# A change to a kernel

A Trainium2 kernel in raw Bass. Each change is traced through the code before it is run; then its result is given, and at the end why.

## The inputs

The reference program's inputs, by name, type and shape:

~~~text
x: float32 [16, 256, 256]
cond_1024: float32 [16, 256]
fside_BxS_0: float32 [16, 256]
mask_BxS_bk0: bool [16, 256]
L0_cond_ada_w: float32 [256, 1536]
L0_cond_ada_b: float32 [1536]
L0_cond_ssm_w1: float32 [256, 256]
L0_cond_ssm_b1: float32 [256]
L0_cond_ssm_w2: float32 [256, 256]
L0_cond_ssm_b2: float32 [256]
L0_cond_ff_w1: float32 [256, 512]
L0_cond_ff_b1: float32 [512]
L0_cond_ff_w2: float32 [512, 256]
L0_cond_ff_b2: float32 [256]
L1_cond_W_mod: float32 [256, 1536]
L1_cond_b_mod: float32 [1536]
L1_cond_W_qkv: float32 [256, 3072]
L1_cond_W_out: float32 [1024, 256]
L1_cond_b_out: float32 [256]
L1_cond_W1: float32 [256, 1024]
L1_cond_b1: float32 [1024]
L1_cond_W2: float32 [1024, 256]
L1_cond_b2: float32 [256]
L2_cond_ada_w: float32 [256, 768]
L2_cond_ada_b: float32 [768]
L2_cond_ssm_w1: float32 [256, 256]
L2_cond_ssm_b1: float32 [256]
L2_cond_ssm_w2: float32 [256, 256]
L2_cond_ssm_b2: float32 [256]
L2_cond_bwd_w1: float32 [256, 256]
L2_cond_bwd_b1: float32 [256]
L2_cond_bwd_w2: float32 [256, 256]
L2_cond_bwd_b2: float32 [256]
L2_cond_ffada_w: float32 [256, 768]
L2_cond_ffada_b: float32 [768]
L2_cond_ff_w1: float32 [256, 512]
L2_cond_ff_b1: float32 [512]
L2_cond_ff_w2: float32 [512, 256]
L2_cond_ff_b2: float32 [256]
L3_cond_Wq: float32 [256, 256]
L3_cond_bq: float32 [256]
L3_cond_Wk: float32 [256, 256]
L3_cond_bk: float32 [256]
L3_cond_Wv: float32 [256, 256]
L3_cond_bv: float32 [256]
L3_cond_W1: float32 [256, 1024]
L3_cond_b1: float32 [1024]
L3_cond_W2: float32 [1024, 256]
L3_cond_b2: float32 [256]
L3_cond_Wc: float32 [512, 1536]
L3_cond_bc: float32 [1536]
L3_cond_ln1_g: float32 [256]
L3_cond_ln1_b: float32 [256]
L3_cond_ln2_g: float32 [256]
L3_cond_ln2_b: float32 [256]
~~~

## The kernel

This version passes the check below. Parts that the changes do not touch are left out, as marked.

~~~python
from contextlib import ExitStack
import concourse.bass as bass
from concourse import mybir
ALU = mybir.AluOpType
ACT = mybir.ActivationFunctionType
F32 = mybir.dt.float32
F32R = mybir.dt.float32r
I32 = mybir.dt.int32
U8 = mybir.dt.uint8
AX_X = mybir.AxisListType.X
P = 128
BATCH, SEQ, D = 16, 256, 256
TPB = SEQ // P
DC = D // P
ROWW = TPB * D
HEADS, DH = 16, 64
INNER = HEADS * DH
PAIRS = HEADS // 2
GB = 2
GROUPS = BATCH // GB
GW = GB * SEQ
NPH = 8
L1_ATTN, L2_SSM, L3_ATTN, L3_FF = 2, 4, 6, 7
HID = {0: 256, 1: 512, 3: 1024, 4: 512, 5: 512, 7: 1024}
ACTF = {0: ACT.Gelu, 1: ACT.Gelu_apprx_tanh, 3: ACT.Gelu, 4: ACT.Gelu, 5: ACT.Gelu_apprx_tanh, 7: ACT.Gelu}
EPS = [1e-6, 1e-6, 1e-5, 1e-5, 1e-6, 1e-6, 1e-5, 1e-5]
def bass_cond_blocks(nc, t, out):
# ... lines 28 to 42 left out
    SLICES = [1] + [GROUPS if p - 1 in HID else BATCH for p in range(1, NPH)]
# ... lines 44 to 55 left out
    VEC_SRC, BIAS_AT, LN_AT = [], {}, {}
    def vec_rows(src):
        at = sum(v.shape[0] // P for v in VEC_SRC)
        VEC_SRC.append(src)
        return at
    for p, names in BIASES.items():
        BIAS_AT[p] = [vec_rows(t[n]) for n in names][0]
    for j in range(2):
        for v in "gb":
            LN_AT[v, j] = vec_rows(t[f"L3_cond_ln{j + 1}_{v}"])
# ... lines 66 to 73 left out
    with ctx:
        def sb(name, shape, dt=F32, scope=ctx):
            return scope.enter_context(nc.sbuf_tensor(name, shape, dt))
        def sem(name):
            return ctx.enter_context(nc.semaphore(name))
        x = sb("x", [P, BATCH * ROWW])
        stage = sb("stage", [P, 1024])
        mod = sb("mod", [P, NPH, 2, DC, BATCH])
        vecs = sb("vecs", [P, NVEC])
        ident = sb("ident", [P, P])
        maski = sb("maski", [P, BATCH * TPB], I32)
        spacer = sb("spacer", [P, 8])
        mcur = sb("mcur", [P, GB, TPB], I32)
        stats = [sb(f"stats{j}", [P, TPB, 6]) for j in range(GB)]
        meanvar = [sb(f"meanvar{j}", [P, TPB, 2]) for j in range(GB)]
        vareps = [sb(f"vareps{j}", [P, TPB]) for j in range(GB)]
        rstd = [sb(f"rstd{j}", [P, TPB]) for j in range(GB)]
        mhalf = sb("mhalf", [P, TPB])
        xn = [sb(f"xn{j}", [P, ROWW]) for j in range(GB)]
        nf = [sb(f"nf{j}", [P, ROWW]) for j in range(GB)]
        pro = ExitStack()
        kcs = [t[w].shape[0] // P for w, _, _ in ADA]
        widths = [t[w].shape[1] for w, _, _ in ADA]
        adaw = [sb("adaw0", [P, kcs[0], widths[0]], scope=pro)]
        condrows = sb("condrows", [3 * NC, P], scope=pro)
        mask8 = sb("mask8", [3 * NC, P], U8, scope=pro)
        vecrows = sb("vecrows", [NVEC, P], scope=pro)
        pro.close()
        ffn = ExitStack()
        nT = [[sb(f"nT{k}_{i}", [P, DC, GW], F32R, ffn) for k in ("hi", "lo")] for i in range(2)]
        HRING = 4
        hf = [sb(f"hf{i}", [P, GW], scope=ffn) for i in range(HRING)]
        hh = [sb(f"hh{i}", [P, GW], F32R, ffn) for i in range(HRING)]
        hl = [sb(f"hl{i}", [P, GW], F32R, ffn) for i in range(HRING)]
        xb = sb("xb", [P, GB, ROWW], scope=ffn)
        upd = sb("upd", [P, GB, ROWW], scope=ffn)
        act2 = sb("act2", [P, GB, ROWW], scope=ffn)
        gates = sb("gates", [P, 2 * GB, 2 * D], scope=ffn)
# ... lines 112 to 121 stand in the diff
        axb = sb("axb", [P, ROWW], scope=att)
        aupd = sb("aupd", [P, ROWW], scope=att)
        agate = sb("agate", [P, 2 * D], scope=att)
        smax = [sb(f"smax{i}", [P, TPB], scope=att) for i in range(2)]
        nmax = [sb(f"nmax{i}", [P, TPB], scope=att) for i in range(2)]
        rsum = [sb(f"rsum{i}", [P, TPB], scope=att) for i in range(2)]
        rinv = [sb(f"rinv{i}", [P, TPB], scope=att) for i in range(2)]
        front_a, front_b = DC * HID[0] + HID[0] // P * D, DC * HID[1] + HID[1] // P * D
        def weight_tile(name, words, front, others):
            scope = ExitStack()
            sb(f"{name}_front", [P, front], scope=scope)
            made = [sb(n, shape, scope=scope) for n, shape in others]
            scope.close()
            return sb(name, [P, words], F32R), made
        wahi, m = weight_tile("WAhi", 8192, front_a, [(f"adaw{n}", [P, kcs[n], widths[n]]) for n in (1, 2, 3)])
        adaw += m
        walo, m = weight_tile("WAlo", 8192, front_a, [("adaw4", [P, kcs[4], widths[4]])])
        adaw += m
        wbhi, (crow, gbrow) = weight_tile("WBhi", 4096, front_b,
                                          [("crow", [BATCH, 6 * D]),
                                           ("gbrow", [BATCH, 2 * D])])
        wblo, (abrow, b2row) = weight_tile("WBlo", 4096, front_b,
                                           [("abrow", [BATCH, 6 * D]),
                                            ("b2row", [BATCH, 2 * D])])
        WA, WB = [wahi, walo], [wbhi, wblo]
        bwdrow = sb("bwdrow", [BATCH, D])
        condT = sb("condT", [P, 2, BATCH, DC])
        siluT = sb("siluT", [P, BATCH, DC])
        gain = sb("gain", [P, 2, DC, BATCH])
        be = sb("be", [P, 2, DC, BATCH])
        bank = [ctx.enter_context(nc.psum_tensor(f"bank{i}", [P, 512], F32)) for i in range(8)]
        T_BANKS = [bank[7], bank[6]]
        C_BANK = bank[6]
        def w_tiles(p):
            W = WA if p % 2 == 0 else WB
            n1 = DC * W1_COLS[p]
            v1 = [w[:, 0:n1].rearrange("p (k m) -> p k m", k=DC) for w in W]
            if not W2_CHUNKS[p]:
                return v1, None
            v2 = [w[:, n1:n1 + W2_CHUNKS[p] * D].rearrange("p (k m) -> p k m", m=D) for w in W]
            return v1, v2
        pro_loads = sem("pro_loads"); x_loaded = sem("x_loaded"); mask_rows = sem("mask_rows"); cond_tp = sem("cond_tp"); cond_cols = sem("cond_cols")
        consts = sem("consts"); ident_zero = sem("ident_zero"); silu_ready = sem("silu_ready"); x_rest = sem("x_rest"); x_mid = sem("x_mid"); cond_loaded = sem("cond_loaded")
        c_loaded = sem("c_loaded"); c_mm = sem("c_mm"); c_done = sem("c_done"); c_stored = sem("c_stored")
        c_step = sem("c_step"); ada_loaded = [sem(f"ada_loaded{m}") for m in range(len(ADA))]
        w_loaded = sem("w_loaded"); w_hi = sem("w_hi"); w_lo = sem("w_lo")
        phase_end = sem("phase_end")
        gate_loaded = [sem(f"gate_loaded{i}") for i in range(2 * GB)]
        ln_stats_s = sem("ln_stats"); ln_mv = sem("ln_mv"); ln_ve = sem("ln_ve"); ln_rstd = sem("ln_rstd")
        ln_xn = sem("ln_xn"); ln_tp = sem("ln_tp"); ln_nf = sem("ln_nf"); ln_lo = sem("ln_lo")
        u_mm = sem("u_mm"); h_act = sem("h_act"); h_lo = sem("h_lo")
# ... lines 173 to 179 stand in the diff
        prob_ready = sem("prob_ready"); prob_ready1 = sem("prob_ready1"); pt_mm = sem("pt_mm"); pt_hi = sem("pt_hi")
        pt_lo = sem("pt_lo"); pv_mm = sem("pv_mm"); o_hi = sem("o_hi"); o_lo = sem("o_lo")
        out_mm = sem("out_mm"); ay_taken = sem("ay_taken"); axb_ready = sem("axb_ready")
        aupd_ready = sem("aupd_ready"); ax_new = sem("ax_new"); agate_loaded = sem("agate_loaded")
        b_q = sem("b_q"); b_k = sem("b_k"); b_v = sem("b_v")
        q_hi = sem("q_hi"); q_lo = sem("q_lo"); k_hi = sem("k_hi"); k_lo = sem("k_lo")
        ENGINES = 4
        def end_phase(eng, p, signs=True):
            if signs:
                eng.drain().then_inc(phase_end, 1)
            ends = 1 + sum(not chained(q + 1) for q in range(p + 1))
            eng.wait_ge(phase_end, ENGINES * ends)
        def xs(b):
            return x[:, bass.ds(b * ROWW, ROWW)]
        def split3(pe, dst, lhs, rhs, start, stop):
            pe.matmul(dst, lhs[1], rhs[0], start=start, stop=False, skip_group_check=True)
            pe.matmul(dst, lhs[0], rhs[1], start=False, stop=False, skip_group_check=True)
            return pe.matmul(dst, lhs[0], rhs[0], start=False, stop=stop, skip_group_check=True)
        def slice_views(p, s):
            n, at, views = SLICES[p], 0, []
            for w, which, k0, m0 in PARTS[p]:
                kc, m = w.shape[0] // P, w.shape[1]
                ms = m // n
                src = w.rearrange("(k p) m -> p k m", p=P)[:, :, bass.ds(s * ms, ms)]
                st = stage[:, at:at + kc * ms].rearrange("p (k m) -> p k m", k=kc)
                tiles = w_tiles(p)[0 if which == "w1" else 1]
                hi, lo = (v[:, k0:k0 + kc, bass.ds(s * ms + m0, ms)] for v in tiles)
                views.append((src, st, hi, lo))
                at += kc * ms
            return views
        def weights_load(sp, p, s):
            if p < NPH:
                if p > 0:
                    sp.wait_ge(w_lo, SLICE_BASE[p] + s)
                for src, st, _, _ in slice_views(p, s):
                    sp.dma_start(st, src).then_inc(w_loaded, 16)
        def weights_hi(dve, p, s):
            if p < NPH:
                views = slice_views(p, s)
                dve.wait_ge(w_loaded, LOAD_BASE[p] + 16 * len(views) * (s + 1))
                if p == L1_ATTN:
                    n = min(max(INNER - s * (3 * INNER // SLICES[p]), 0), 3 * INNER // SLICES[p])
                    if n:
                        st = views[0][1]
                        dve.tensor_scalar(st[:, :, 0:n], st[:, :, 0:n], float(DH) ** -0.5, None, ALU.mult
                                          ).then_inc(q_scaled, 1)
                        dve.wait_ge(q_scaled, s + 1)
                for _, st, hi, _ in views:
                    last = dve.tensor_copy(hi, st)
                last.then_inc(w_hi, 1)
        def weights_lo(pool, p, s):
            if p < NPH:
                pool.wait_ge(w_hi, SLICE_BASE[p] + s + 1)
                for _, st, hi, lo in slice_views(p, s):
                    last = pool.tensor_tensor(lo, st, hi.bitcast(F32), ALU.subtract)
# ... lines 235 to 238 left out
        def ln_stats(dve, p, b, j):
# ... lines 240 to 246 left out
            for k in range(TPB):
                last = dve.bn_stats(stats[j][:, k, :], x[:, bass.ds(b * ROWW + k * D, D)])
# ... lines 249 to 257 left out
            dve.tensor_scalar(vareps[j][:, :], meanvar[j][:, :, 1], EPS[p], None, ALU.add).then_inc(ln_ve, 1)
# ... lines 259 to 261 left out
        def ln_norm(dve, p, b, j):
# ... lines 263 to 266 left out
            for k in range(TPB):
                last = dve.tensor_scalar(xn[j][:, k * D:(k + 1) * D], x[:, bass.ds(b * ROWW + k * D, D)],
                                         meanvar[j][:, k, 0:1], rstd[j][:, k:k + 1], ALU.subtract, ALU.mult)
# ... lines 270 to 287 left out
        def ln_transpose(pe, p, b, j):
# ... lines 289 to 295 left out
            for c in range(DC):
                for k in range(TPB):
                    last = pe.transpose(T[:, c * SEQ + k * P:c * SEQ + (k + 1) * P],
                                        xn[j][:, k * D + c * P:k * D + (c + 1) * P], ident[:, :])
            last.then_inc(ln_tp, 1)
        def ln_modulate(act, p, b, j, hi, parts=range(DC)):
# ... lines 302 to 306 left out
            for c in parts:
                for dst in (nf[j][:, c * SEQ:(c + 1) * SEQ], hi[c]):
                    last = act.activation(dst, T[:, c * SEQ:(c + 1) * SEQ], ACT.Identity,
# ... lines 310 to 313 left out
        def ln_rest(dve, p, b, j, hi, lo):
            dve.wait_ge(ln_nf, p * BATCH + b + 1)
            dve.tensor_tensor(lo, nf[j][:, :].rearrange("p (c r) -> p c r", c=DC), hi.bitcast(F32),
                              ALU.subtract).then_inc(ln_lo, 1)
# ... lines 318 to 320 left out
        STEPS = []
        for m in range(len(ADA)):
            STEPS += [("rows", m, at, min(512, widths[m] - at)) for at in range(0, widths[m], 512)]
# ... lines 324 to 331 left out
        def cond_step_tensor(pe, k):
            kind, m, at, w = STEPS[k]
            B = c_bank(k)
            if k >= FIRST - 1:
                pe.wait_ge(c_done, k)
            if kind == "rows":
                if at == 0:
# ... lines 339 to 343 left out
                for c in range(kcs[m]):
                    last = pe.matmul(B[0:BATCH, 0:w], src[c], adaw[m][:, c, at:at + w],
                                     start=c == 0, stop=c == kcs[m] - 1)
            else:
                for n, p in enumerate(PHASES_OF[m]):
# ... lines 349 to 356 left out
        def cond_step_vector(dve, k):
# ... lines 358 to 361 left out
            kind, m, at, w = STEPS[k]
            dve.wait_ge(c_mm, k + 1)
            if kind == "rows":
                if at == 0:
# ... lines 366 to 368 left out
                dve.tensor_tensor(crow[:, at:at + w], c_bank(k)[0:BATCH, 0:w], abrow[:, at:at + w], ALU.add
# ... lines 370 to 372 left out
            if L2_SSM in PHASES_OF[m]:
                then(dve.tensor_tensor(b2row[:, 0:D], b2row[:, 0:D], bwdrow[:, :], ALU.add))
            for n, p in enumerate(PHASES_OF[m]):
# ... lines 376 to 385 left out
                dve.tensor_scalar(one, turned[:, n, 0, :, :], 1.0, None, ALU.add)
                last = dve.tensor_copy(sh, turned[:, n, 1, :, :])
                if block3:
                    then(last)
                    for c in range(DC):
                        g, b = (vecs[:, LN_AT[v, j] + c:LN_AT[v, j] + c + 1] for v in "gb")
                        dve.tensor_scalar(mod[:, p, 0, c, :], gain[:, j, c, :], g, None, ALU.mult)
                        last = dve.scalar_tensor_tensor(mod[:, p, 1, c, :], gain[:, j, c, :], b, be[:, j, c, :],
                                                        ALU.mult, ALU.add)
            last.then_inc(c_done, 1)
        def cond_loads(sp, m):
# ... lines 397 to 399 left out
            for n, p in enumerate(PHASES_OF[m]):
# ... lines 401 to 403 left out
        def cond_store(sp, m):
            sp.wait_ge(c_done, TURN[m] + 1)
            for n, p in enumerate(PHASES_OF[m]):
# ... lines 407 to 433 left out
        def ff_hidden(pe, p, g, i, c):
            w1, _ = w_tiles(p)
# ... lines 436 to 440 left out
            for k in range(DC):
                last = split3(pe, U_BANKS[c % 2][:, :], [w[:, k, c * P:(c + 1) * P] for w in w1],
                              [m[:, k, :] for m in nT[i]], k == 0, k == DC - 1)
            last.then_inc(u_mm, 1)
        def ff_activate(act, p, g, i, c):
# ... lines 446 to 450 left out
            at = BIAS_AT[p] + c
            for dst in (hf[r], hh[r]):
                last = act.activation(dst[:, :], U_BANKS[c % 2][:, :], ACTF[p], bias=vecs[:, at:at + 1])
            last.then_inc(h_act, 1)
        def ff_rest(dve, p, g, i, c):
            n, r = chunk_no(p, g, c), ring(p, i, c)
            dve.wait_ge(h_act, n + 1)
            dve.tensor_tensor(hl[r][:, :], hf[r][:, :], hh[r][:, :].bitcast(F32), ALU.subtract).then_inc(h_lo, 1)
        def ff_output(pe, p, g, i, c):
            _, w2 = w_tiles(p)
# ... lines 461 to 464 left out
            for r in range(GB * TPB):
                last = split3(pe, Y_BANKS[i][r // TPB][:, (r % TPB) * D:(r % TPB + 1) * D],
# ... lines 467 to 469 left out
        def gate_row(i, j, half):
            return gates[:, GB * i + j, half * D:(half + 1) * D].unsqueeze(1).to_broadcast([P, TPB, D])
# ... lines 472 to 475 left out
        def ff_take(dve, p, g, i):
            for j in range(GB):
# ... lines 478 to 481 left out
                half = 1 if p == L3_FF else 0
                dve.tensor_tensor(rows_of(upd[:, j, :]), rows_of(Y_BANKS[i][j][:, :]), gate_row(i, j, half),
                                  ALU.add if half else ALU.mult).then_inc(y_taken, 1)
        def ff_add(dve, p, g, i, batches=range(GB)):
            for j in batches:
                n = GB * (GROUP_BASE[p] + g) + j
                b = GB * g + j
                if p == L3_FF:
                    dve.wait_ge(gated2, n - GB * GROUP_BASE[L3_FF] + 1)
                    dve.tensor_tensor(xs(b), xs(b), act2[:, j, :], ALU.add).then_inc(x_new, 1)
# ... lines 492 to 494 left out
                if p == L2_SSM:
# ... lines 496 to 498 left out
                    dve.tensor_tensor(upd[:, j, :], upd[:, j, :], xb[:, j, :], ALU.add).then_inc(x_tmp, 1)
# ... lines 500 to 509 left out
                else:
                    dve.tensor_tensor(xs(b), upd[:, j, :], xb[:, j, :], ALU.add).then_inc(x_new, 1)
# ... lines 512 to 521 left out
        def nT_unit(i, j):
            return [m[:, :, j * SEQ:(j + 1) * SEQ] for m in nT[i]]
        def chained(p):
            return p in HID and p - 1 in HID
        def at(p, g):
# ... lines 527 to 529 left out
        def ln_unit(name, eng, p, g, i, j):
            b = GB * g + j
            hi, lo = nT_unit(i, j)
            if name == "tensor":
                ln_transpose(eng, p, b, j)
            if name == "scalar":
# ... lines 536 to 539 left out
                ln_modulate(eng, p, b, j, [hi[:, c, :] for c in range(DC)])
            if name == "vector":
                ln_rest(eng, p, b, j, hi, lo)
        def head_unit(name, eng, p, b):
            hi, lo = nT_unit(0, b) if p in HID else (m[:, :, :] for m in aT)
            if name == "tensor":
                ln_transpose(eng, p, b, b)
            if name == "scalar":
                ln_modulate(eng, p, b, b, [hi[:, c, :] for c in range(DC)])
            if name == "vector":
                ln_rest(eng, p, b, b, hi, lo)
        def ff_body(name):
            def body(eng, p, g, i, left):
# ... lines 553 to 555 left out
                first = isinstance(g, int) and g == 0
                prev = (p - 1, GROUPS - 1, 1) if first and follows else None if first else (p, g - 1, 1 - i)
                reach = left + 2 * GB if goes_on else left
                la = (i + ah) % 2
                units = [(*at(p, g + ah), la, j) for j in range(GB)] if reach >= ah else []
                norms = []
                if reach >= ah + 1:
                    pn, gn = at(p, g + ah + 1)
# ... lines 564 to 566 left out
                if first and p == 1:
# ... lines 568 to 570 left out
                slices = [0, 1] if first else [g + 1] if left > 0 else []
                for c in range(C):
                    k = c + LOOK
                    nxt = None
                    if k // C <= reach:
                        pn, gn = at(p, g + k // C)
# ... lines 577 to 600 left out
                    if name == "vector":
# ... lines 602 to 606 left out
                        if c == stats_at:
                            if p == 0 and first:
# ... lines 609 to 640 left out
                if name == "gpsimd":
# ... lines 642 to 648 left out
                    else:
                        for j in range(GB):
# ... lines 651 to 653 left out
                            eng.tensor_tensor(rows_of(xb[:, j, :]), rows_of(xs(GB * g + j)), gate_row(i, j, 1),
                                              ALU.add).then_inc(xb_ready, 1)
# ... lines 656 to 706 left out
                ff_norms(name, eng, p, g + 1)
                if f:
                    for c in [g] if ah > 1 else range(LOOK):
                        f(eng, p, 0, 0, c)
        def ff_phase(name, eng, p):
            body = ff_body(name)
            if not chained(p):
                ff_start(name, eng, p)
            if p == 0:
                for g in range(GROUPS):
                    body(eng, p, g, g % 2, GROUPS - 1 - g)
                return
            for g in range(2):
                body(eng, p, g, g, GROUPS - 1 - g)
            for g in range(2, GROUPS - 2):
                body(eng, p, g, g % 2, GROUPS - 1 - g)
            for g in range(GROUPS - 2, GROUPS):
                body(eng, p, g, g % 2, GROUPS - 1 - g)
        PROJ, SB_, PTB, OB, YB = bank[0:2], bank[2:4], (bank[4], bank[7]), bank[5], bank[6]
        PROJ_AT = {1: ("qk", 3), 2: ("v", 1, 0), 3: ("qk", 4), 4: ("v", 1, 1), 5: ("qk", 5), 7: ("qk", 6), 9: ("qk", 7),
                   11: ("qk", 0), 12: ("v", 0, 0), 13: ("qk", 1), 14: ("v", 0, 1), 15: ("qk", 2)}
        PROJ_SLOTS = sorted(PROJ_AT)
        NPROJ = len(PROJ_AT)
        LN_SLOT = 10
        AHEAD = [s for s in PROJ_SLOTS if s > LN_SLOT]
        HEAD_SLOTS = (12, 14)
        LAST_OWN = 9
        A = L1_ATTN
        def item(b, s):
            return len(AHEAD) + NPROJ * b + PROJ_SLOTS.index(s)
        def qk_item(own, j):
            s = [n for n in PROJ_SLOTS if PROJ_AT[n] == ("qk", j)][0]
            return item(own - 1 if s > LN_SLOT else own, s)
        def v_item(own, half):
            s = [n for n in PROJ_SLOTS if PROJ_AT[n] == ("v", half, 1)][0]
# ... lines 742 to 750 stand in the diff
            (w, _), cols = w_tiles(A), what[1]
            pe.wait_ge(ln_lo, A * BATCH + own + 1)
            if k >= 2:
                pe.wait_ge(proj_lo, k - 1)
            if what[0] == "qk":
                for h in range(2):
                    for c in range(DC):
                        col = h * INNER + cols * P
                        last = split3(pe, ring[:, h * SEQ:(h + 1) * SEQ], [v[:, c, col:col + P] for v in w],
                                      [m[:, c, :] for m in aT], c == 0, c == DC - 1)
            else:
                _, half, tile = what
                col = 2 * INNER + half * 512
                for c in range(DC):
                    last = split3(pe, ring[:, :], [m[:, c, tile * P:(tile + 1) * P] for m in aT],
                                  [v[:, c, col:col + 512] for v in w], c == 0, c == DC - 1)
            last.then_inc(proj_mm, 1)
        def proj_scalar(act, b, s):
            what, k, own = PROJ_AT[s], item(b, s), owner(b, s)
            src = PROJ[PROJ_SLOTS.index(s) % 2]
            act.wait_ge(proj_mm, k + 1)
            if what[0] == "qk":
                n = PAIRS * own + what[1]
                if n >= 2:
                    act.wait_ge(s_mm, 2 * n - 2)
                act.activation(qk[n % 2][0][:, :], src[:, :], ACT.Copy).then_inc(proj_hi, 1)
            else:
                _, half, tile = what
# ... lines 779 to 787 stand in the diff
            dve.wait_ge(proj_hi, k + 1)
            if what[0] == "qk":
                hi, lo = qk[(PAIRS * own + what[1]) % 2]
                dve.tensor_tensor(lo[:, :], src[:, :], hi[:, :].bitcast(F32), ALU.subtract).then_inc(proj_lo, 1)
# ... lines 792 to 800 stand in the diff
            pe.wait_ge(proj_lo, qk_item(own, j) + 1)
            if n:
                pe.wait_ge(exp_ready, 2 * n)
            for q in range(TPB):
                for a, b, first in ((lo, hi, True), (hi, lo, False), (hi, hi, False)):
                    mm = [pe.matmul(SB_[h][:, q * SEQ:(q + 1) * SEQ],
                                    a[h * DH:(h + 1) * DH, q * P:(q + 1) * P],
                                    b[h * DH:(h + 1) * DH, SEQ:2 * SEQ],
                                    start=first, stop=b is hi and not first, skip_group_check=True)
                          for h in range(2)]
            mm[0].then_inc(s_mm, 1)
            mm[1].then_inc(s_mm, 1)
        def score_max(dve, H, src, i):
            dve.wait_ge(s_mm, H + 1)
            if H >= 2:
                dve.wait_ge(exp_ready, H - 1)
            dve.tensor_reduce(nmax[i][:, :], src.rearrange("p (q k) -> p q k", q=TPB), AX_X, ALU.max,
                              negate=True).then_inc(nmax_ready, 1)
        def score_exp(act, n, src, i, dst, scale):
            act.wait_ge(nmax_ready, n + 1)
            if n >= 2:
                act.wait_ge(pt_mm, n - 1)
                act.wait_ge(rinv_ready, n - 1)
            for q in range(TPB):
                last = act.activation(dst[:, q, :], src[:, q * SEQ:(q + 1) * SEQ], ACT.Exp, scale=scale,
                                      bias=nmax[i][:, q:q + 1], accum_out=rsum[i][:, q:q + 1])
            last.then_inc(exp_ready, 1)
        def prob_inverse(dve, H, i):
            dve.wait_ge(exp_ready, H + 1)
            if H >= 2:
                dve.wait_ge(prob_ready, H - 1)
            dve.reciprocal(rinv[i][:, :], rsum[i][:, :]).then_inc(rinv_ready, 1)
        def prob_weigh(pool, H, i, dst):
            pool.wait_ge(rinv_ready, H + 1)
            for q in range(TPB):
                last = pool.tensor_scalar(dst[:, q, :], dst[:, q, :], rinv[i][:, q:q + 1], None, ALU.mult)
            last.then_inc(prob_ready, 1)
        def prob_transpose(pe, H, src, i, base):
            n = base + H
            ring = 1 if base else 2
            pe.wait_ge(prob_ready, n + 1)
            if base:
                pe.wait_ge(prob_ready1, H + 1)
            if not early(n, ring):
                pe.wait_ge(pt_lo, n + 1 - ring)
            for c in range(TPB):
                for q in range(TPB):
                    last = pe.transpose(PTB[i][:, c * SEQ + q * P:c * SEQ + (q + 1) * P],
                                        src[:, q, c * P:(c + 1) * P], ident[:, :])
            last.then_inc(pt_mm, 1)
        def pt_read(act, H, i, base):
            n = base + H
            act.wait_ge(pt_mm, n + 1)
            if not early(n, 2):
                act.wait_ge(pv_mm, n - 1)
            act.activation(pt[i][0][:, :], PTB[i][:, :], ACT.Copy).then_inc(pt_hi, 1)
        def pt_rest(dve, H, i, base):
            dve.wait_ge(pt_hi, base + H + 1)
            dve.tensor_tensor(pt[i][1][:, :], PTB[i][:, :], pt[i][0][:, :].bitcast(F32), ALU.subtract
                              ).then_inc(pt_lo, 1)
        def head_values(pe, own, h):
# ... lines 862 to 886 stand in the diff
            if j == 0 and not early(b, 1):
                pe.wait_ge(ay_taken, b)
            for r in range(TPB):
                last = split3(pe, YB[:, r * D:(r + 1) * D], [m[:, r * P:(r + 1) * P] for m in oT[j % 2]],
                              [w[:, j, :] for w in w2], j == 0 and r == 0, j == PAIRS - 1)
            last.then_inc(out_mm, 1)
        def res_vector(dve, p, b, src, done, count, n):
            dve.wait_ge(done, count)
            dve.wait_ge(agate_loaded, 16 * (n + 1))
            row = agate[:, 0:D].unsqueeze(1).to_broadcast([P, TPB, D])
            dve.tensor_tensor(aupd[:, :].rearrange("p (k d) -> p k d", k=TPB),
                              src[:, :].rearrange("p (k d) -> p k d", k=TPB), row, ALU.mult
                              ).then_inc(ay_taken, 1)
            dve.wait_ge(ay_taken, n + 1)
            dve.wait_ge(axb_ready, n + 1)
            dve.tensor_tensor(xs(b), aupd[:, :], axb[:, :], ALU.add).then_inc(ax_new, 1)
        def res_gpsimd(pool, b, n):
            pool.wait_ge(agate_loaded, 16 * (n + 1))
            if not early(n, 1):
                pool.wait_ge(ax_new, n)
            row = agate[:, D:2 * D].unsqueeze(1).to_broadcast([P, TPB, D])
            pool.tensor_tensor(axb[:, :].rearrange("p (k d) -> p k d", k=TPB),
                               xs(b).rearrange("p (k d) -> p k d", k=TPB), row, ALU.add
                               ).then_inc(axb_ready, 1)
        def gate_load(sp, p, b, n):
            if not early(n, 1):
                sp.wait_ge(ax_new, n)
            sp.dma_start(agate[:, :], gate_scratch[p, bass.ds(b, 1), :].to_broadcast([P, 2 * D])
                         ).then_inc(agate_loaded, 16)
        aT_hi = [aT[0][:, c, :] for c in range(DC)]
        def mh_slots(b, first, last):
            for i in range(HEADS):
                def head(o):
                    h = i + o
                    if (h < 0 and first) or (h >= HEADS and last):
                        return None
                    return (HEADS * b + h, h % HEADS)
                yield i, head(2), head(0), head(-1), head(1)
        def mh_projected(name, eng, b, i, first, last):
            s = (i - 1) % HEADS
            if s in PROJ_AT and not (i == 0 and first) and not (last and i > LN_SLOT):
                f = {"scalar": proj_scalar, "vector": proj_vector}
                f[name](eng, b if i else b - 1, s)
        def mh_tensor(pe, b, first, last):
            for i, ahead, now, prev, _ in mh_slots(b, first, last):
                if i % 2 == 0 and ahead:
                    pair_scores(pe, ahead[0] // HEADS, ahead[1] // 2)
                prob_transpose(pe, now[0], prob[i % 2], i % 2, 0)
                if i == LAST_OWN and not last:
                    pe.wait_ge(proj_lo, item(b, LAST_OWN))
                    ln_transpose(pe, A, b + 1, 0)
                if last and i in HEAD_SLOTS:
                    pe.wait_ge(proj_lo, NPROJ * BATCH)
                    head_unit("tensor", pe, A + 1, HEAD_SLOTS.index(i))
                if i in PROJ_AT and not (last and i > LN_SLOT):
                    proj_tensor(pe, b, i)
                if i % 2 == 0 and (i >= 4 or not first):
                    j = (i // 2 - 2) % PAIRS
                    own = b if i >= 4 else b - 1
                    out_project(pe, PAIRS * own + j, j, own)
                if prev:
                    head_values(pe, b if i else b - 1, prev[1])
            if last:
                head_values(pe, b, 15)
                out_project(pe, PAIRS * b + 6, 6, b)
                out_project(pe, PAIRS * b + 7, 7, b)
# ... lines 953 to 959 stand in the diff
                    ln_modulate(act, A, b + 1, 0, aT_hi, [1])
                if ahead:
                    score_exp(act, ahead[0], SB_[i % 2], i % 2, prob[i % 2], 1.0)
                if i == LAST_OWN and not last:
                    act.wait_ge(proj_mm, item(b, LAST_OWN) + 1)
                    ln_modulate(act, A, b + 1, 0, aT_hi, [0])
                if last and i in HEAD_SLOTS:
# ... lines 967 to 973 stand in the diff
                    prob_inverse(dve, nxt[0], (i + 1) % 2)
# ... lines 975 to 982 stand in the diff
                if i == LN_SLOT and not last:
                    ln_rest(dve, A, b + 1, 0, aT[0][:, :, :], aT[1][:, :, :])
                if last and i in HEAD_SLOTS:
                    head_unit("vector", dve, A + 1, HEAD_SLOTS.index(i))
                if last and i == HEAD_SLOTS[0] - 2:
                    head_norms("vector", dve, A + 1)
                if i == 4 and not last:
                    ln_stats(dve, A, b + 1, 0)
                if i == 3 and not first:
                    res_vector(dve, A, b - 1, YB, out_mm, PAIRS * b, b - 1)
# ... lines 993 to 999 stand in the diff
            return PAIRS * (b if j >= 0 else b - 1) + j % PAIRS, j % 2
        def mh_gpsimd(pool, b, first, last):
# ... lines 1002 to 1007 stand in the diff
                    weights_lo(pool, A + 1, b)
                if i == 9:
# ... lines 1010 to 1025 stand in the diff
            for s in AHEAD:
                f[name](eng, -1, s)
            if name == "tensor":
                pair_scores(eng, 0, 0)
            for h in range(2):
                if name == "vector":
                    score_max(eng, h, SB_[h][:, :], h)
                if name == "scalar":
                    score_exp(eng, h, SB_[h], h, prob[h], 1.0)
            if name == "vector":
                prob_inverse(eng, 0, 0)
        def mh_phase(eng, body):
            body(eng, 0, True, False)
            for b in range(1, BATCH - 1):
                body(eng, b, False, False)
            body(eng, BATCH - 1, False, True)
        QB, KB, VB, S1, O1 = bank[0], bank[1], bank[2], bank[3], bank[5]
        S6 = L3_ATTN
# ... lines 1044 to 1052 stand in the diff
            dve.tensor_reduce(smax[0][:, :], S1[:, :].rearrange("p (q k) -> p q k", q=TPB), AX_X,
                              ALU.max).then_inc(max_ready, 1)
            dve.wait_ge(max_ready, b + 1)
            dve.wait_ge(exp_ready, n - 1)
            dve.tensor_scalar(nmax[0][:, :], smax[0][:, :], -SCALE1, None, ALU.mult).then_inc(nmax_ready, 1)
        def sh_scale(dve, b):
            dve.wait_ge(exp_ready, H0 + b + 1)
            dve.wait_ge(prob_ready, H0 + b - 1)
            if b >= 2:
                dve.wait_ge(prob_ready1, b - 1)
            dve.reciprocal(rinv[0][:, :], rsum[0][:, :]).then_inc(rinv_ready, 1)
            dve.wait_ge(rinv_ready, H0 + b + 1)
            dve.tensor_scalar(prob[0][:, 0, :], prob[0][:, 0, :], rinv[0][:, 0:1], None, ALU.mult).then_inc(prob_ready, 1)
        def sh_scale1(act, b):
            act.wait_ge(rinv_ready, H0 + b + 1)
            act.activation(prob[0][:, 1, :], prob[0][:, 1, :], ACT.Copy, scale=rinv[0][:, 1:2]).then_inc(prob_ready1, 1)
        def sh_qk(pe, b, j, which):
            (w, _) = w_tiles(S6)
            pe.wait_ge(ln_lo, S6 * BATCH + b + 1)
            B, lo, s = ((QB, q_lo, b_q), (KB, k_lo, b_k))[which]
            if not early(b, 1):
                pe.wait_ge(lo, b)
            for m in range(DC):
                for c in range(DC):
                    col = which * D + m * P
                    last = split3(pe, B[:, m * SEQ:(m + 1) * SEQ], [v[:, c, col:col + P] for v in w],
                                  [a[:, c, :] for a in a1[j]], c == 0, c == DC - 1)
            last.then_inc(s, 1)
        def sh_v(pe, b, j):
            (w, _) = w_tiles(S6)
            if b:
                pe.wait_ge(v_lo, b)
            for r in range(TPB):
                for c in range(DC):
                    last = split3(pe, VB[:, r * D:(r + 1) * D], [a[:, c, r * P:(r + 1) * P] for a in a1[j]],
                                  [v[:, c, 2 * D:3 * D] for v in w], c == 0, c == DC - 1)
            last.then_inc(b_v, 1)
        def sh_scores(pe, b):
# ... lines 1091 to 1093 left out
            for q in range(TPB):
                for c in range(DC):
                    last = split3(pe, S1[:, q * SEQ:(q + 1) * SEQ],
                                  [m[:, c * SEQ + q * P:c * SEQ + (q + 1) * P] for m in qk1],
                                  [m[:, c * SEQ:(c + 1) * SEQ] for m in kk1], c == 0, c == DC - 1)
            last.then_inc(s_mm, 1)
        def sh_values(pe, b, j):
# ... lines 1101 to 1103 left out
            for q in range(TPB):
                for c in range(TPB):
                    last = split3(pe, O1[:, q * D:(q + 1) * D],
                                  [m[:, c * SEQ + q * P:c * SEQ + (q + 1) * P] for m in pt[0]],
                                  [m[:, c * D:(c + 1) * D] for m in vv1[j]], c == 0, c == TPB - 1)
            last.then_inc(pv_mm, 1)
        QK_OF = ((QB, qk1, b_q, q_hi, q_lo, 0), (KB, kk1, b_k, k_hi, k_lo, DC))
        def sh_qk_hi(act, b):
            for B, dst, mm, hi, _, at in QK_OF:
                act.wait_ge(mm, b + 1)
                act.wait_ge(s_mm, H0 + b)
                for m in range(DC):
                    n = BIAS_AT[S6] + at + m
                    l = act.activation(dst[0][:, m * SEQ:(m + 1) * SEQ], B[:, m * SEQ:(m + 1) * SEQ],
                                       ACT.Identity, bias=vecs[:, n:n + 1])
                l.then_inc(hi, 1)
        def sh_qk_lo(dve, b):
            for B, dst, _, hi, lo, at in QK_OF:
                dve.wait_ge(hi, b + 1)
                for m in range(DC):
                    n = BIAS_AT[S6] + at + m
                    cols = slice(m * SEQ, (m + 1) * SEQ)
                    l = dve.scalar_tensor_tensor(dst[1][:, cols], B[:, cols], vecs[:, n:n + 1],
                                                 dst[0][:, cols].bitcast(F32), ALU.add, ALU.subtract)
                l.then_inc(lo, 1)
        def sh_v_hi(act, b, j):
            act.wait_ge(b_v, b + 1)
            act.wait_ge(pv_mm, H0 + b - 1)
            act.activation(vv1[j][0], VB[:, :], ACT.Copy).then_inc(v_hi, 1)
        def sh_v_lo(dve, b, j):
            dve.wait_ge(v_hi, b + 1)
            dve.tensor_tensor(vv1[j][1], VB[:, :], vv1[j][0].bitcast(F32), ALU.subtract).then_inc(v_lo, 1)
# ... lines 1136 to 1151 left out
        def sh_turn(name, eng, b, i, left):
            n = 1 - i
            first = isinstance(b, int) and b == 0
# ... lines 1155 to 1174 left out
            if name == "vector":
# ... lines 1176 to 1178 left out
                if not first:
# ... lines 1180 to 1238 left out
        def program(eng, name, mh_body, signs=True):
# ... lines 1240 to 1250 left out
        row_srcs = [(condrows[n * NC:(n + 1) * NC, :], t[name].rearrange("b (k p) -> (b k) p", p=P))
                    for n, name in enumerate(("cond_1024", "fside_BxS_0"))]
# ... lines 1253 to 1259 left out
        def _(sp):
# ... lines 1261 to 1268 left out
            for dst, src in row_srcs[1:]:
                sp.dma_start(dst, src).then_inc(pro_loads, 16)
# ... lines 1271 to 1281 left out
        def _(act):
# ... lines 1283 to 1289 left out
        def _(pe):
# ... lines 1291 to 1304 left out
        def _(dve):
# ... lines 1306 to 1325 left out
        def _(pool):
# ... lines 1327 to 1335 left out
def kernel(**inputs):
# ... lines 1337 to 1346 left out
    out = nc.dram_tensor("out", (BATCH, SEQ, D), F32, kind="ExternalOutput").ap()
# ... lines 1348 to 1350 left out
~~~

## The check

Each version is built for the chip and then run in the instruction-level simulator with its race detector on. The run must end, and the outputs must be finite and agree with the reference within bounds. A version can fail by a data race, a semaphore race, a deadlock, NaN or inf, wrong values, a read of memory that it has not written, or a refusal by the build. The simulator fills memory that was never written with NaN and refuses most reads of bytes that still belong to an earlier tile.

## Change 1, to the kernel above

~~~diff
--- before.py
+++ after.py
@@ -112,10 +112,12 @@
         ffn.close()
         att = ctx
         aT = [sb(f"aT{k}", [P, DC, SEQ], F32R, att) for k in ("hi", "lo")]
-        spare = sb("spare", [P, 1024], scope=att)
+        spare = sb("spare", [P, 2048], scope=att)
         qk = [[sb(f"qk{k}{i}", [P, 2 * SEQ], F32R, att) for k in ("hi", "lo")] for i in range(2)]
-        VP = 3 * DH
-        vv = [sb(f"v{k}", [P, TPB, PAIRS * VP], F32R, att) for k in ("hi", "lo")]
+        VP = 4 * DH
+        vv = sb("vv", [P, TPB, PAIRS * VP], F32R, att)
+        of = [sb(f"of{i}", [P, SEQ], scope=att) for i in range(2)]
+        oc = sb("oc", [P, SEQ], scope=att)
         prob = [sb(f"prob{i}", [P, TPB, SEQ], scope=att) for i in range(2)]
         pt = [[sb(f"pt{k}{i}", [P, 2 * SEQ], F32R, att) for k in ("hi", "lo")] for i in range(2)]
         oT = [[sb(f"oT{k}{i}", [P, SEQ], F32R, att) for k in ("hi", "lo")] for i in range(2)]
@@ -173,7 +175,7 @@
         w2_mm = sem("w2_mm"); y_taken = sem("y_taken"); xb_ready = sem("xb_ready");
         gelu2 = sem("gelu2"); gated2 = sem("gated2")
         x_new = sem("x_new"); x_tmp = sem("x_tmp"); x_stored = sem("x_stored")
-        zeros = sem("zeros"); q_scaled = sem("q_scaled")
+        o_corr = sem("o_corr"); o_sum = sem("o_sum"); q_scaled = sem("q_scaled")
         proj_mm = sem("proj_mm"); proj_hi = sem("proj_hi"); proj_lo = sem("proj_lo")
         v_hi = sem("v_hi"); v_lo = sem("v_lo"); s_mm = sem("s_mm"); max_ready = sem("max_ready")
         nmax_ready = sem("nmax_ready"); exp_ready = sem("exp_ready"); rinv_ready = sem("rinv_ready")
@@ -742,9 +744,9 @@
             return item(own - 1 if s > LN_SLOT else own, s)
         def owner(b, s):
             return b + 1 if s > LN_SLOT else b
-        def v_heads(m, tile, half):
-            cols = m[:, tile, half * 4 * VP:(half + 1) * 4 * VP].rearrange("p (j w) -> p j w", w=VP)
-            return [cols[:, :, 0:DH], cols[:, :, 2 * DH:VP]]
+        def v_heads(tile, half):
+            cols = vv[:, tile, half * 4 * VP:(half + 1) * 4 * VP].rearrange("p (j w d) -> p j w d", w=4, d=DH)
+            return cols[:, :, 0:4:3, :], cols[:, :, 1:3, :]
         def proj_tensor(pe, b, s):
             what, k, own = PROJ_AT[s], item(b, s), owner(b, s)
             ring = PROJ[PROJ_SLOTS.index(s) % 2]
@@ -779,9 +781,7 @@
                 if own:
                     act.wait_ge(pv_mm, HEADS * (own - 1) + 8 * (half + 1))
                 heads4 = src[:, :].rearrange("p (j h d) -> p j h d", h=2, d=DH)
-                for h, dst in enumerate(v_heads(vv[0], tile, half)):
-                    last = act.activation(dst, heads4[:, :, h, :], ACT.Copy)
-                last.then_inc(proj_hi, 1)
+                act.activation(v_heads(tile, half)[0], heads4, ACT.Copy).then_inc(proj_hi, 1)
         def proj_vector(dve, b, s):
             what, k, own = PROJ_AT[s], item(b, s), owner(b, s)
             src = PROJ[PROJ_SLOTS.index(s) % 2]
@@ -792,9 +792,8 @@
             else:
                 _, half, tile = what
                 heads4 = src[:, :].rearrange("p (j h d) -> p j h d", h=2, d=DH)
-                for h, (hi, lo) in enumerate(zip(v_heads(vv[0], tile, half), v_heads(vv[1], tile, half))):
-                    last = dve.tensor_tensor(lo, heads4[:, :, h, :], hi.bitcast(F32), ALU.subtract)
-                last.then_inc(proj_lo, 1)
+                hi, lo = v_heads(tile, half)
+                dve.tensor_tensor(lo, heads4, hi.bitcast(F32), ALU.subtract).then_inc(proj_lo, 1)
         def pair_scores(pe, own, j):
             n = PAIRS * own + j
             hi, lo = qk[n % 2]
@@ -862,25 +861,40 @@
             H = HEADS * own + h
             pe.wait_ge(pt_lo, H + 1)
             pe.wait_ge(proj_lo, v_item(own, h // 8) + 1)
-            if H == 0:
-                pe.wait_ge(zeros, 1)
             if h % 2 == 0 and H:
-                pe.wait_ge(o_lo, H // 2)
-            i, at = h // 2 % 2, h // 2 * VP + h % 2 * DH
+                pe.wait_ge(o_sum, H)
             for c in range(TPB):
-                last = split3(pe, OB[:, i * SEQ:(i + 1) * SEQ], [m[:, c, at:at + P] for m in vv],
-                              [m[:, c * SEQ:(c + 1) * SEQ] for m in pt[h % 2]],
-                              c == 0 and h % 2 == 0, c == TPB - 1 and h % 2 == 1)
+                for m in (1, 0):
+                    last = pe.matmul(OB[:, h % 2 * SEQ:(h % 2 + 1) * SEQ], vv[:, c, h * P:(h + 1) * P],
+                                     pt[h % 2][m][:, c * SEQ:(c + 1) * SEQ],
+                                     start=c == 0 and m == 1, stop=c == TPB - 1 and m == 0, skip_group_check=True)
             last.then_inc(pv_mm, 1)
-        def o_read(act, pair, i):
+        def o_halves(j):
+            main, rest = slice(j * DH, (j + 1) * DH), slice((1 - j) * DH, (2 - j) * DH)
+            return main, rest, slice(j * SEQ, (j + 1) * SEQ)
+        def o_read(act, pair):
             act.wait_ge(pv_mm, 2 * pair + 2)
+            if pair:
+                act.wait_ge(o_sum, 2 * pair)
+            for j in range(2):
+                main, rest, cols = o_halves(j)
+                act.activation(oc[main, :], OB[rest, cols], ACT.Copy).then_inc(o_corr, 1)
+        def o_add(dve, pair, i):
             if pair >= 2:
-                act.wait_ge(out_mm, pair - 1)
-            act.activation(oT[i][0][:, :], OB[:, i * SEQ:(i + 1) * SEQ], ACT.Copy).then_inc(o_hi, 1)
-        def o_rest(dve, pair, i):
-            dve.wait_ge(o_hi, pair + 1)
-            dve.tensor_tensor(oT[i][1][:, :], OB[:, i * SEQ:(i + 1) * SEQ], oT[i][0][:, :].bitcast(F32),
-                              ALU.subtract).then_inc(o_lo, 1)
+                dve.wait_ge(o_lo, pair - 1)
+            for j in range(2):
+                main, _, cols = o_halves(j)
+                dve.wait_ge(o_corr, 2 * pair + 2)
+                dve.tensor_tensor(of[i][main, :], OB[main, cols], oc[main, :], ALU.add).then_inc(o_sum, 1)
+        def o_round(dve, pair, i):
+            dve.wait_ge(o_sum, 2 * pair + 2)
+            if pair >= 2:
+                dve.wait_ge(out_mm, pair - 1)
+            dve.tensor_copy(oT[i][0][:, :], of[i][:, :]).then_inc(o_hi, 1)
+        def o_rest(pool, pair, i):
+            pool.wait_ge(o_hi, pair + 1)
+            pool.tensor_tensor(oT[i][1][:, :], of[i][:, :], oT[i][0][:, :].bitcast(F32),
+                               ALU.subtract).then_inc(o_lo, 1)
         def out_project(pe, pair, j, b):
             _, w2 = w_tiles(A)
             pe.wait_ge(o_lo, pair + 1)
@@ -953,7 +967,7 @@
         def mh_scalar(act, b, first, last):
             for i, ahead, now, prev, nxt in mh_slots(b, first, last):
                 if i % 2 and (i > 1 or not first):
-                    o_read(act, *mh_pair(b, i))
+                    o_read(act, mh_pair(b, i)[0])
                 mh_projected("scalar", act, b, i, first, last)
                 pt_read(act, now[0], i % 2, 0)
                 if i == LN_SLOT and not last:
@@ -967,7 +981,7 @@
                     act.wait_ge(proj_mm, NPROJ * BATCH)
                     head_unit("scalar", act, A + 1, HEAD_SLOTS.index(i))
             if last:
-                o_read(act, PAIRS * b + 7, 1)
+                o_read(act, PAIRS * b + 7)
         def mh_vector(dve, b, first, last):
             for i, ahead, now, prev, nxt in mh_slots(b, first, last):
                 if nxt:
@@ -975,8 +989,10 @@
                 if ahead:
                     score_max(dve, ahead[0], SB_[i % 2][:, :], i % 2)
                 if i % 2 and (i > 1 or not first):
-                    o_rest(dve, *mh_pair(b, i))
+                    o_add(dve, *mh_pair(b, i))
                 mh_projected("vector", dve, b, i, first, last)
+                if i % 2 and (i > 1 or not first):
+                    o_round(dve, *mh_pair(b, i))
                 if i == 6 and not last:
                     ln_norm(dve, A, b + 1, 0)
                 pt_rest(dve, now[0], i % 2, 0)
@@ -993,7 +1009,8 @@
                 if i == 7:
                     weights_hi(dve, A + 1, b)
             if last:
-                o_rest(dve, PAIRS * b + 7, 1)
+                o_add(dve, PAIRS * b + 7, 1)
+                o_round(dve, PAIRS * b + 7, 1)
                 res_vector(dve, A, b, YB, out_mm, PAIRS * b + PAIRS, b)
         def mh_pair(b, i):
             j = (i - 3) // 2
@@ -1002,6 +1019,8 @@
             for i, ahead, now, prev, nxt in mh_slots(b, first, last):
                 if nxt:
                     prob_weigh(pool, nxt[0], (i + 1) % 2, prob[(i + 1) % 2])
+                if i % 2 and (i > 1 or not first):
+                    o_rest(pool, *mh_pair(b, i))
                 if i == 5 and not last:
                     ln_rsqrt(pool, A, b + 1, 0)
                 if i == 7:
@@ -1010,16 +1029,13 @@
                     res_gpsimd(pool, b, b)
                 if last and i == HEAD_SLOTS[0] - 2:
                     head_norms("gpsimd", pool, A + 1)
+            if last:
+                o_rest(pool, PAIRS * b + 7, 1)
         def mh_sync(sp, b, first, last):
             weights_load(sp, A + 1, b)
             gate_load(sp, A, b, b)
         def mh_start(name, eng):
             if name == "gpsimd":
-                for m in vv:
-                    pads = m[:, :, :].bitcast(F32).rearrange("p t (j w) -> p t j w", w=VP)[:, :, :, DH:2 * DH]
-                    for k in range(TPB):
-                        last = eng.memset(pads[:, k, :, :], 0.0)
-                last.then_inc(zeros, 1)
                 prob_weigh(eng, 0, 0, prob[0])
                 return
             f = {"tensor": proj_tensor, "scalar": proj_scalar, "vector": proj_vector}
@@ -1044,9 +1060,9 @@
         SCALE1 = float(D) ** -0.5
         H0 = HEADS * BATCH
         qk1, kk1 = qk
-        vv1 = [[m[:, 0, i * ROWW:(i + 1) * ROWW] for m in vv] for i in range(2)]
+        vv1 = [[vv[:, k, i * ROWW:(i + 1) * ROWW] for k in range(2)] for i in range(2)]
         a1 = [[m[:, :, :] for m in aT],
-              [m[:, 1, 0:ROWW].rearrange("p (c r) -> p c r", c=DC) for m in vv]]
+              [vv[:, k, 2 * ROWW:3 * ROWW].rearrange("p (c r) -> p c r", c=DC) for k in range(2)]]
         def sh_max(dve, b):
             n = H0 + b
             dve.wait_ge(s_mm, n + 1)
~~~

### Trace

1. Hunks in order.
   - Tiles: `spare` goes from 1024 to 2048 words. `VP` goes from 192 to 256. The two `vv` tiles of 3072 words become one of 4096. `of` (2×256) and `oc` (256) are new.
   - Semaphores: `zeros` goes; `o_corr` and `o_sum` come.
   - `v_heads`: returns hi and lo views inside the one `vv`.
   - `proj_scalar`, `proj_vector`: one instruction per V item, still one increment of `proj_hi` or `proj_lo`.
   - `head_values`: two matmuls per c, into OB (bank 5) columns by head parity, waiting on `o_sum`.
   - `o_read` (ACT), `o_add` and `o_round` (DVE), `o_rest` (now Pool): the output chain.
   - `mh_scalar`, `mh_vector`, `mh_gpsimd`: new calls. `mh_start`: the pad memset goes.
   - Phase 6: `vv1` and `a1[1]` are re-cut from `vv`.

2. Space and aliasing. The att words change by +1024 (`spare`), 4096-6144 (`vv`) and +768 (`of`, `oc`), a net -256, so 1 KiB less. The att tiles share addresses with the closed ffn scope.
   - ffn in words: nT 0..4096, hf/hh/hl 4096..10240, xb 10240, upd 11264, act2 12288, gates 13312..15360.
   - New att: aT 0..1024, spare ..3072, qk ..5120, vv ..9216, of ..9728, oc ..9984, prob ..11008, pt ..13056, oT ..14080, axb ..14592, aupd ..15104, agate ..15616.
   - The end still lies past 15360, so `smax` and the weight tiles stay clear of ffn.

   Is anything used across a phase boundary at a moved address? `head_unit` for phase 3 or 7 writes `nT[0]`, words 0..2048. These are aT, guarded by the `proj_lo` wait `NPROJ * BATCH` in phase 2, and `spare`, which no printed line accesses. For the attention phases it writes only `aT` at 0..1024, which is `nT[0]` hi, while the last FF group has i = 1 and uses `nT[1]`.

   `agate` now lies partly over gates row 3 (14848..15360), where it used to lie outside ffn. `end_phase` makes its caller wait on `phase_end` even with `signs=False`. The sync program that calls it is left out. On the printed lines, the barrier covers this.

3. `v_heads`. With half = 1 the range is 1024..2048, split as j = 4, w = 4, d = 64. `0:4:3` picks w 0 and 3; `1:3` picks 1 and 2. Thus the even head holds (hi, lo) and the odd head (lo, hi), and head h starts at word h·128. `heads4` is [P,4,2,64], the same shape as both views. The hi view needs three free steps (256, 192, 1). The Trainium skill gives `s3s3d3_tt` as three 3-D patterns and operands as step/count pairs with partitions handled apart, so three free dims fit. The DVE subtract has one PSUM input, `heads4`.

4. Overwriting V. For own = 1, half = 0, ACT waits for `pv_mm` ≥ 8: heads 0..7 are done, which read words 0..1024, exactly the half written. The DVE lo write follows `proj_hi`. `head_values` waits for `proj_lo`. The pads that `zeros` protected no longer exist, because all four w blocks are written before use; the only printed wait on `zeros` goes too.

5. `head_values`. Each head runs c = 0 (m = 1, 0), then c = 1 (m = 1, 0), with `start` only on the first matmul. Head 0 fills columns 0..256, head 1 columns 256..512 of the same bank. Does head 1's start damage head 0? It clears bits over the whole bank, as the Trainium skill states of `first_mm`, but not data, and head 0's group has already ended, since matmuls run in program order. The values stay.

   Even head: rows 0..63 are vhi·pt, rows 64..127 are vlo·pt. Odd head: the other way round. `o_halves(0)` gives main 0..64, rest 64..128, columns 0..256; `o_halves(1)` mirrors it. Main plus rest is v·pt for each head, in the row order that `out_project` expects.

6. The OB reader chain. ACT waits `pv_mm` ≥ 2·pair+2 and copies rest to `oc`, raising `o_corr` by 2. DVE waits `o_corr` ≥ 2·pair+2 before either add, so ACT and DVE never read bank 5 together. PE's next even head waits `o_sum` ≥ H: at H = 2 that is 2, both adds of pair 0; at H = 240 it is 240, pair 119. An odd head needs no wait of its own, since its even partner already held back the bank. No bank conflict appears.

   ACT reads partitions 64.. and writes 0..; each operand's start is its own dim 0, and both are quadrant starts. The DVE add has one SBUF tensor input, on the same start as the other operands, so the two-SBUF-input hang does not apply.

7. Reuse of `oc`, `of`, `oT`.
   - `oc`: ACT waits `o_sum` ≥ 2·pair, so the old reads are over.
   - `of[i]`: `o_add` waits `o_lo` ≥ pair-1. This is Pool's read for pair-2, which itself followed DVE's `o_hi`.
   - All 128 rows are written by the two adds before `o_round`, which waits `o_sum` ≥ 2·pair+2. That covers the same-engine read-after-write.
   - `oT[i][0]`: `o_round` waits `out_mm` ≥ pair-1. `oT[i][1]` on Pool follows through `o_hi`.
   - PE waits `o_lo` alone, which carries `o_hi` with it.
   - Pool touches only `of` and `oT` in SBUF, no PSUM.
   - Both `oT` halves are written as F32R by computing instructions, the same forms as `weights_hi` and `weights_lo`.

8. Deadlock, first body. PE slots 1 and 2 run heads 0 and 1. In slot 3 ACT starts with `o_read` (pv_mm 2). DVE does `prob_inverse` for head 4, `score_max` for head 5, both fed by PE slot 2, then `o_add`. PE at the end of slot 3 needs `o_sum` 2 for head 2, and nothing in DVE before that add needs PE slot 3. `o_round` follows the projection of slot 2, whose PE and ACT work is earlier. Pool does `prob_weigh` for head 4 first, then `o_rest`, giving `o_lo` 1 for `out_project` in PE slot 4. No cycle.

9. Middle and wrap. At b = 1, i = 1, `mh_pair` gives j = -1, pair 7, buffer 1. PE ran head 15 in slot 0. PE head 16 in slot 1 waits `o_sum` 16, from DVE slot 1. Out-project 7 is in PE slot 2, after Pool's `o_rest` in slot 1; `res_vector` in DVE slot 3 waits `out_mm` 8. `o_round` for pair 8 in slot 3 needs `out_mm` 7, from PE slot 0. `ln_rsqrt`, `weights_lo` and `res_gpsimd` on Pool come after `o_rest` in their slots, and none of that `o_rest`'s inputs depends on them.

10. Last body. After the loop ACT does `o_read` for pair 127, DVE `o_add` and `o_round`, Pool `o_rest` with buffer 1. PE's head 14 in slot 15 waits `o_sum` 254, pair 126, added in DVE slot 15. Totals of `o_hi` and `o_lo` stay 128, so any later count is unmoved. `o_corr`, `o_sum`, `o_hi` and `o_lo` each have one incrementing engine within the phase.

11. Phase 6. `vv[:, k, 0:1024]` holds `vv1[0]` and `vv1[1]`, 1024..1536 holds `a1[1]`. They are disjoint and within 2048. Index 0 stays hi, 1 stays lo. The F32R dtype is unchanged.

12. Weighing. No fault was found. The riskiest new access is the rewriting of single-buffered OB by the next even head, closed by `pe.wait_ge(o_sum, H)`, with the ACT/DVE reads ordered by `dve.wait_ge(o_corr, 2 * pair + 2)`. What remains open is the builder's view of the stepped three-dim view and the unseen sync program around `agate`. The forecast is a pass.

Verdict before the run: it passes the check (chance of passing: 83 in 100).

### Result

The version passed the check. It also gave the right result on a Trainium2 chip.

## Why change 1 passed

A near version failed with a data race:

~~~text
RaceCondition: Single-core race (core 0)
WRITE(gates) without proper synchronization with prior op READ(WAhi) which is PE instruction #96, but this WRITE is only synchronized with PE instructions through #81. The current op is SDMA packets on HWDGE queue of SP (qSPDynamicHW) engines 0,1,2,3,4,5,6,7,8,9,10,11,12,13,14,15 (#44 on engine 0).
Prior Instruction I-6390 :  PE Matmult out=[dt.float32@bank0_set:[[512, 128], [1, 512]]] in=[dt.float32r@nThi_0_set:[[1024, 128], [1, 512]], dt.float32r@WAhi_set:[[8192, 128], [1, 128]]] start_tensor_calc=False stop_tensor_calc=False tile_size=(128, 128) tile_position=(0, 0) 
[cut]
~~~

From that version to this one:

~~~diff
--- before.py
+++ after.py
@@ -113,5 +113,5 @@
         att = ctx
         aT = [sb(f"aT{k}", [P, DC, SEQ], F32R, att) for k in ("hi", "lo")]
-        spare = sb("spare", [P, 1024], scope=att)
+        spare = sb("spare", [P, 2048], scope=att)
         qk = [[sb(f"qk{k}{i}", [P, 2 * SEQ], F32R, att) for k in ("hi", "lo")] for i in range(2)]
         VP = 4 * DH
~~~

`ffn.close()` frees the ffn addresses, and the attention tiles then reuse them. The weight tiles, allocated after the attention tiles, are in use while the ffn tiles are. The printed shapes put `gates` at words 13312 to 15360, counted from the start of that scope. Change 1 alters `spare`, `vv`, `of` and `oc`. With `spare` at 2048 words, `agate` ends at 15616, so `smax` and then `WAhi` begin past 15360. The line `spare = sb("spare", [P, 2048], scope=att)` keeps them apart; it is padding, since no printed line accesses `spare`.

The near version differs only there. With 1024 words `agate` ends at 14592; the four small pairs add 16 words if unpadded, so `WAhi` starts near 14608, and about its first 752 words lie inside `gates`. The message names that pair: a DMA from the SP queue writes `gates` without synchronization with the read of `WAhi` by PE Matmult I-6390; the write is synchronized with PE instructions only through #81, and the read is #96. The matmult reads `nThi_0` and `WAhi`, so it is a feed-forward matmul on even-phase weights. By the message, no wait orders this gate load against that weight read; the lines that load `gates` are left out, and that the two tiles were never meant to share bytes is inferred. The disjointness rule comes from the code's layout, the race from the message. The chip run shows a right result for the passing version; the near version has no chip run shown.

The trace in hindsight. The forecast was right. Step 2 decided it: it added up the attention tiles and found "The end still lies past 15360, so `smax` and the weight tiles stay clear of ffn", which recounts correctly (15616 against 15360). Step 12 ranks the rewriting of OB as riskiest, while the near version broke at the layout of step 2. The pass settles both doubts left open there: the build accepted the stepped view, and the simulator reported no race on `agate` over `gates`. That second point rested on left-out lines of the sync program and on `end_phase`.

To carry over. When a change resizes tiles allocated after a closed scope, add up in words where later, longer-lived tiles start, and check that they stay past the closed scope's end; an apparently unused tile may be the padding that keeps them there.
